# A change to a kernel

A Trainium2 kernel in raw Bass. Each change is traced through the code before it is run; then its result is given, and at the end why.

## The inputs

From the reference program:

~~~python
kernel_name = 'mk_adj_resnorm_d2_adj_r2_ce7e87'
~~~

The reference program's inputs, by name, type and shape:

~~~text
x: float32 [128, 128, 512]
adj: float32 [128, 128, 128]
L0_gnn_Wq: float32 [512, 512]
L0_gnn_Wk: float32 [512, 512]
L0_gnn_Wv: float32 [512, 512]
L0_gnn_Wo: float32 [512, 512]
L1_gnn_router_w: float32 [512, 4]
L1_gnn_router_b: float32 [4]
L1_gnn_expert_w: float32 [4, 512, 512]
L1_gnn_bn_gamma: float32 [4, 512]
L1_gnn_bn_beta: float32 [4, 512]
~~~

## The kernel

This version passes the check below. Parts that the changes do not touch are left out, as marked.

~~~python
from contextlib import ExitStack
import concourse.bass as bass
from concourse import mybir
F32 = mybir.dt.float32
F32R = mybir.dt.float32r
U32 = mybir.dt.uint32
ALU = mybir.AluOpType
ACT = mybir.ActivationFunctionType
AX_X = mybir.AxisListType.X
P = 128
HEADS = 16
EPS = 1e-5
BIG = 3.0e38
UNROLL = 4
KEPT_EVERY = UNROLL
SPAN = 4 * UNROLL
GROUP = 4
def passes(hi_a, lo_a, hi_b, lo_b):
    return ((hi_a, hi_b), (hi_a, lo_b), (lo_a, hi_b))
def is_kept(s):
    return s % KEPT_EVERY == KEPT_EVERY - 1 or s % SPAN == SPAN - 2
def kept_tile(kept, more_kept, s, quad, span):
    if s % SPAN == SPAN - 2:
        return more_kept[:, bass.ds(span, 1), :].rearrange("p a n -> p (a n)")
    return kept[:, bass.ds(quad, 1), :].rearrange("p a n -> p (a n)")
def attention_phase(nc, io, W_hi, W_lo, w_stage, expert_w_in, ident, ones, g_x1, adj_t, hand_over, kept, pair,
                    x1_dram, B, D):
    C = D // P
    HD = D // HEADS
    HC = P // HD
    HALF_SCALE = 0.5 * float(D) ** -0.5
    GN, HALF_N = GROUP * P, GROUP * P // 2
    UNITS = 2 * C // GROUP
    E = len(expert_w_in)
    HEAD_UNITS = 4 * C + UNITS
    TAIL = 2 * UNROLL
    Q, K, V, O = range(4)
    def columns(half):
        return slice(0, GN) if half is None else slice(half * HALF_N, (half + 1) * HALF_N)
    TAIL_UNITS = [(n, 0) for n in range(UNITS, 2 * C)] + [(n, 1) for n in range(UNITS, 2 * C)]
    TAIL_COUNTS = (2, 2, 2, 3, 3, 0, 0, 0)
    def units_so_far(t):
        if t < B - TAIL:
            return HEAD_UNITS + UNITS * t
        return HEAD_UNITS + UNITS * (B - TAIL) + sum(TAIL_COUNTS[:t - (B - TAIL)])
    def units_of_step(t, s, g, last):
        if not last:
            first = (s + 1) % UNROLL * UNITS
            par = (g + 1 + (s + 1) // UNROLL) % 2
            return [(HEAD_UNITS + UNITS * t + k, first + k, None, par) for k in range(UNITS)]
        m = units_so_far(t) - units_so_far(B - TAIL)
        return [(units_so_far(B - TAIL) + m + k, *TAIL_UNITS[m + k], 1)
                for k in range(TAIL_COUNTS[t - (B - TAIL)])]
    e_hi_done, e_lo_done, g_x1_in, g_adj_in, ones_done, x1_out, y_ps, ps_y, router, router_in, zeroed = hand_over
    with ExitStack() as ctx:
        def sb(name, shape, dt=F32):
            return ctx.enter_context(nc.sbuf_tensor(name, shape, dt))
        def sem(name):
            return ctx.enter_context(nc.semaphore(name))
        def heads_wide(at):
            return kept[:, at:at + C, :].rearrange("p a n -> p (a n)")
        neg_s, probs, probs_t = heads_wide(0), heads_wide(C), heads_wide(2 * C)
        x_nat, v_sb, x1 = kept[:, 12:16], kept[:, 16:20], kept[:, 20:24]
        xt_stage = kept[:, 24:28]
        res = kept[:, 28:30]
        adj_nat = kept[:, 30].rearrange("p (u n) -> p u n", u=UNROLL)
        qk = [(g_x1, w_stage[:, 0]), pair]
        expert_staged = [w_stage[:, 0], w_stage[:, 1], w_stage[:, 0], kept[:, 0:C]]
        staged = [w_stage[:, 0], w_stage[:, 1], x1, kept[:, 2 * C:3 * C]]
        def small(at, n):
            return kept[:, 31, at:at + n]
        xt_hi = sb("xt_hi", [P, 2, C, GN], F32R)
        xt_lo = sb("xt_lo", [P, 2, C, GN], F32R)
        o_hi = sb("o_hi", [P, C, P], F32R)
        o_lo = sb("o_lo", [P, C, P], F32R)
        neg_max = small(0 * HEADS, HEADS)
        row_sum = small(1 * HEADS, HEADS)
        abs_max = small(2 * HEADS, HEADS)
        inv_sum = small(3 * HEADS, HEADS)
        row_scale = small(4 * HEADS, HEADS)
        stats = sb("stats", [P, 2, 6])
        mean_var = sb("mean_var", [P, 2, 2])
        var_eps = sb("var_eps", [P, 2])
        rstd = small(5 * HEADS, 2)
        minus_half = small(6 * HEADS, 1)
        others = [ctx.enter_context(nc.psum_tensor(f"att_bank{i}", [P, D], F32)) for i in range(4)]
        bank = [ps_y[1][:, 0], ps_y[1][:, 1], others[0], others[1], ps_y[0][:, 0], ps_y[0][:, 1], others[2], others[3]]
        BANK_A, BANK_B, BANK_O, BANK_WO = 4, 5, 6, 7
        w_in = [sem(f"w_in{i}") for i in range(4)]
        w_hi_done, w_lo_done = sem("w_hi_done"), sem("w_lo_done")
        xt_first, xt_in = [sem(f"xt_first{i}") for i in range(2)], sem("xt_in")
        x_in = [sem(f"x_in{i}") for i in range(UNROLL)]
        adj_in = [sem(f"adj_in{i}") for i in range(UNROLL)]
        xt_hi_done, xt_lo_done = sem("xt_hi_done"), sem("xt_lo_done")
        qk_ps = sem("qk_ps")
        qk_done = [sem("qk_even_done"), sem("qk_odd_done")]
        v_ps, v_done = sem("v_ps"), sem("v_done")
        s_ps, min_done, abs_done = sem("s_ps"), sem("min_done"), sem("abs_done")
        exp_done, inv_done, scale_done = sem("exp_done"), sem("inv_done"), sem("scale_done")
        probs_done, pt_ps = sem("probs_done"), sem("pt_ps")
        pt_even, pt_odd = sem("pt_even"), sem("pt_odd")
        pv_ps, o_hi_done, o_lo_done, wo_ps = sem("pv_ps"), sem("o_hi_done"), sem("o_lo_done"), sem("wo_ps")
        res_done, stats_done, mv_done, ve_done = sem("res_done"), sem("stats_done"), sem("mv_done"), sem("ve_done")
        rstd_done, x1_done = sem("rstd_done"), sem("x1_done")
        const_done = sem("const_done")
        minima_begun, xt_turn = sem("minima_begun"), sem("xt_turn")
        stats_go = sem("stats_go")
        LAST = B - TAIL
        def for_steps(eng, body):
            with eng.Fori(0, LAST // TAIL) as i:
                for s in range(TAIL):
                    body(i * TAIL + s, s % UNROLL, i * 2 + s // UNROLL, s // UNROLL, False)
            for s in range(TAIL):
                body(LAST + s, s % UNROLL, (LAST + s) // UNROLL, s // UNROLL, True)
        def exists(step, last, ahead):
            return not last or step + ahead < B
        def place_of(t, k, last):
            return (units_so_far(t) + k) % 2 if last else k % 2
        block = ctx.enter_context(nc.Block())
        @block.sync
        def _(sp):
            def load_first_xt(half):
                at = columns(half)
                sp.dma_start(xt_stage[:, :, at], io["x_t"][0][:, :, at]).then_inc(xt_first[half], 16)
            def load_xt(group):
                sp.dma_start(xt_stage[:, :, :], io["x_t"][group]).then_inc(xt_in, 16)
            def load_w(n):
                sp.dma_start(staged[n], io["w"][n]).then_inc(w_in[n], 16)
            load_first_xt(0)
            load_w(Q)
            load_w(K)
            load_first_xt(1)
            sp.dma_start(adj_nat[:, 0], io["adj"][0]).then_inc(adj_in[0], 16)
            for n in (V, O):
                load_w(n)
            sp.wait_ge(xt_lo_done, 2)
            load_xt(1)
            for s in range(1, UNROLL):
                sp.dma_start(adj_nat[:, s], io["adj"][s]).then_inc(adj_in[s], 16)
            for s in range(UNROLL):
                sp.dma_start(x_nat[:, s], io["x"][s]).then_inc(x_in[s], 16)
            def load_expert_w(e, freed, count):
                sp.wait_ge(freed, count)
                sp.dma_start(expert_staged[e], io["expert_w"][e].rearrange("(c p) k -> p c k", p=P))\
                  .then_inc(expert_w_in[e], 16)
            def body(t, s, i, g, last):
                if s == 0 and not last:
                    sp.wait_ge(xt_lo_done, i * 2 + 4)
                    load_xt(i + 2)
                if exists(t, last, UNROLL):
                    sp.wait_ge(min_done, HEADS * (t + 1))
                    sp.dma_start(adj_nat[:, s], io["adj"][t + UNROLL]).then_inc(adj_in[s], 16)
                    sp.wait_ge(res_done, t + 2)
                    sp.dma_start(x_nat[:, s], io["x"][t + UNROLL]).then_inc(x_in[s], 16)
                if last and t == B - 2:
                    load_expert_w(2, e_lo_done, 1)
                    sp.wait_ge(exp_done, HEADS * B)
                    load_expert_w(3, abs_done, C * B)
                sp.wait_ge(x1_done, t + 1)
                sp.dma_start(x1_dram[i][:, s], x1[:, s]).then_inc(x1_out[s], 16)
                if last and t == B - 7:
                    sp.dma_start(router[:, 0:C * E].rearrange("p (c e) -> p c e", c=C),
                                 io["router_w"].rearrange("(c p) e -> p c e", p=P)).then_inc(router_in, 16)
                    sp.dma_start(router[0:1, C * E:C * E + E], io["router_b"].unsqueeze(0)).then_inc(router_in, 16)
                if last and t == B - 6:
                    load_expert_w(0, s_ps, B - 4)
                    load_expert_w(1, w_lo_done, 2)
                if last and t == B - UNROLL:
                    for n in range(UNROLL):
                        sp.wait_ge(x1_out[n], 32)
                        sp.dma_start(g_x1[:, n], x1_dram[0][:, n]).then_inc(g_x1_in[n], 16)
                        sp.dma_start(adj_t[:, n, 0:P], io["adj_t"][n]).then_inc(g_adj_in[n], 16)
            for_steps(sp, body)
        @block.tensor
        def _(pe):
            def qk_unit(u, half, par, b):
                c, which, at = u % C, u // C, columns(half)
                dst = bank[b][:, at]
                todo = [(w, x, k) for w, x in passes(W_hi, W_lo, xt_hi, xt_lo) for k in range(C)]
                for m, (w, x, k) in enumerate(todo):
                    mm = pe.matmul(dst, w[:, which, k, c * P:(c + 1) * P], x[:, par, k, at],
                                   start=m == 0, stop=m == len(todo) - 1)
                mm.then_inc(qk_ps, 1)
            def v_parts(par, j, b):
                todo = [(x, w, k) for x, w in passes(xt_hi, xt_lo, W_hi, W_lo) for k in range(C)]
                for m, (x, w, k) in enumerate(todo):
                    mm = pe.matmul(bank[b][:, :], x[:, par, k, j * P:(j + 1) * P], w[:, V, k, :],
                                   start=m == 0, stop=m == len(todo) - 1)
                    if m == len(todo) - 1:
                        mm.then_inc(v_ps, 1)
                    yield
            def scores(par, j):
                for c in range(C):
                    for r in range(HC):
                        rows = slice(r * HD, (r + 1) * HD)
                        mm = pe.matmul(bank[r][:, c * P:(c + 1) * P],
                                       qk[par][Q][rows, c, j * P:(j + 1) * P],
                                       qk[par][K][rows, c, j * P:(j + 1) * P], start=True, stop=True)
                mm.then_inc(s_ps, 1)
            for n in range(2 * C):
                if n == 0:
                    pe.wait_ge(xt_lo_done, 1)
                if n % C == 0:
                    pe.wait_ge(w_lo_done, n // C + 1)
                if n >= 2:
                    pe.wait_ge(qk_done[n % 2], n // 2)
                qk_unit(n, 0, 0, BANK_B - n % 2)
            for done in qk_done:
                pe.wait_ge(done, C)
            scores(0, 0)
            pe.wait_ge(w_lo_done, 3)
            for s in range(2):
                for _ in v_parts(0, s, BANK_B - s):
                    pass
            pe.wait_ge(xt_lo_done, 2)
            for n in range(2 * C, HEAD_UNITS):
                if n < 2 * C + 2:
                    pe.wait_ge(v_done, n - 2 * C + 1)
                else:
                    pe.wait_ge(qk_done[n % 2], n // 2)
                if n < 4 * C:
                    qk_unit(n - 2 * C, 1, 0, BANK_B - n % 2)
                else:
                    if n == 4 * C:
                        pe.wait_ge(xt_lo_done, 4)
                    qk_unit(n - 4 * C, None, 1, BANK_B - n % 2)
            pe.wait_ge(const_done, 3)
            def first_products(n, two):
                pe.wait_ge(g_x1_in[n], 16)
                pe.wait_ge(g_adj_in[n], 16)
                pe.wait_ge(ones_done, 2)
                for c in range(C):
                    at = c % 2 * (P + 1)
                    mm = pe.matmul(two[c // 2][:, at:at + P + 1], g_x1[:, n, c * P:(c + 1) * P], adj_t[:, n, 0:P + 1],
                                   start=True, stop=True)
                mm.then_inc(y_ps, 1)
            def spin(n, b=BANK_A):
                for m in range(n):
                    pe.matmul(bank[b][:, :], xt_hi[:, 1, 0, 0:P], xt_hi[:, 1, 0, :], start=True, stop=True)
            def body(t, s, i, g, last):
                def transposes(c):
                    pe.wait_ge(probs_done, 4 * t + c + 1)
                    for r in range(HC):
                        h = c * HC + r
                        mm = pe.transpose(bank[c][:, r * P:(r + 1) * P], probs[:, h * P:(h + 1) * P],
# ... lines 246 to 253 stand in the diff
                                       start=True, stop=True)
                    if c == C - 1:
                        mm.then_inc(pv_ps, 1)
                def some_values(n):
                    for _ in range(n):
                        next(values, None)
                if exists(t, last, 2):
                    pe.wait_ge(res_done, t + 1)
                    values = v_parts((g + (s + 2) // UNROLL) % 2, (s + 2) % UNROLL, BANK_WO)
                else:
                    values = iter(())
                pe.wait_ge(v_done, t + 1)
                chain_bound = last and t >= B - 2
                if chain_bound:
                    pe.wait_ge(qk_done[1], units_so_far(B - 1) // 2)
                for c in range(C):
# ... lines 270 to 283 stand in the diff
                    else:
                        pe.wait_ge(qk_done[place], HEAD_UNITS // 2 + t)
                    qk_unit(u, half, par, BANK_B - place)
                units = units_of_step(t, s, g, last)
                if s == UNROLL - 1 and not last:
                    pe.wait_ge(xt_lo_done, i * 2 + 6)
                for k, unit in enumerate(units[:1]):
                    next_unit(*unit, place_of(t, k, last))
                pe.wait_ge(w_lo_done, 4)
                if last and t == B - 1:
                    first_products(0, bank[BANK_A:BANK_B + 1])
                    first_products(1, bank[0:2])
                pe.wait_ge(o_lo_done, t + 1)
                if exists(t, last, 2):
                    pe.wait_ge(v_done, t + 3)
                else:
                    pe.wait_ge(res_done, t + 1)
                todo = [(a, w, k) for a, w in passes(o_hi, o_lo, W_hi, W_lo) for k in range(C)]
                for m, (a, w, k) in enumerate(todo):
                    mm = pe.matmul(bank[BANK_WO][:, :], a[:, k, :], w[:, O, k, :],
                                   start=m == 0, stop=m == len(todo) - 1)
                mm.then_inc(wo_ps, 1)
                for k, unit in enumerate(units[1:], 1):
                    next_unit(*unit, place_of(t, k, last))
            for_steps(pe, body)
            spin(16, 2)
        @block.scalar
        def _(act):
            def cut_w(n):
                act.wait_ge(w_in[n], 16)
                nc.scalar.activation(W_hi[:, n], staged[n], ACT.Copy).then_inc(w_hi_done, 1)
            def copy_qk(n, u, half, par):
                c, which, at = u % C, u // C, columns(half)
                act.wait_ge(qk_ps, n + 1)
                nc.scalar.activation(qk[par][which][:, c, at], bank[BANK_B][:, at], ACT.Copy,
                                     scale=HALF_SCALE if which == Q else 1.0).then_inc(qk_done[0], 1)
            def exps(t, heads):
                for h in heads:
                    act.wait_ge(min_done, HEADS * t + h + 1)
                    nc.scalar.activation(probs[:, h * P:(h + 1) * P], neg_s[:, h * P:(h + 1) * P],
                                         ACT.Exp, bias=neg_max[:, h:h + 1], scale=-1.0,
                                         accum_out=row_sum[:, h:h + 1]).then_inc(exp_done, 1)
            def copy_v(t, s, b):
                act.wait_ge(v_ps, t + 1)
                nc.scalar.activation(v_sb[:, s, :], bank[b][:, :], ACT.Copy).then_inc(v_done, 1)
            def cut_expert(e, freed, last_use):
                act.wait_ge(freed, last_use)
                act.wait_ge(expert_w_in[e], 16)
                nc.scalar.activation(W_hi[:, e], expert_staged[e], ACT.Copy).then_inc(e_hi_done, 1)
            cut_w(Q)
            cut_w(K)
            for n in range(8):
                if n == C:
                    act.wait_ge(w_lo_done, 1)
                    cut_w(V)
                if n % 2 == 0:
                    copy_qk(n, n, 0, 0)
            exps(0, range(0, 6))
            copy_v(0, 0, BANK_B)
            exps(0, range(6, 12))
            copy_v(1, 1, BANK_A)
            exps(0, range(12, HEADS))
            for n in range(2 * C, 4 * C, 2):
                copy_qk(n, n - 2 * C, 1, 0)
                if n == 3 * C - 2:
# ... lines 349 to 357 stand in the diff
                                     ACT.Copy).then_inc(o_hi_done, 1)
                if last and t >= B - 3:
                    e = t - (B - 3)
                    cut_expert(e, *((qk_ps, units_so_far(B - 1)) if e < V else (v_ps, B)))
                here = [(unit, k) for k, unit in enumerate(units_of_step(t, s, g, last)) if place_of(t, k, last) == 0]
                if exists(t, last, 1):
                    exps(t + 1, range(0, 3))
                if exists(t, last, 2):
                    copy_v(t + 2, (s + 2) % UNROLL, BANK_WO)
                for late, heads in ((False, range(3, 9)), (True, range(9, HEADS))):
                    if exists(t, last, 1):
                        exps(t + 1, heads)
                    for unit, k in here:
                        if late == (k > 0):
                            copy_qk(*unit)
            for_steps(act, body)
            cut_expert(O, wo_ps, B)
        @block.vector
        def _(dve):
            def cut_w(n):
                dve.wait_ge(w_hi_done, n + 1)
                nc.vector.tensor_tensor(W_lo[:, n], staged[n], W_hi[:, n].bitcast(F32),
                                        ALU.subtract).then_inc(w_lo_done, 1)
            def rest_of_expert(e):
                dve.wait_ge(e_hi_done, e + 1)
                nc.vector.tensor_tensor(W_lo[:, e], expert_staged[e], W_hi[:, e].bitcast(F32),
                                        ALU.subtract).then_inc(e_lo_done, 1)
            def cut_xt(par, half):
                at = columns(half)
                nc.vector.tensor_copy(xt_hi[:, par, :, at], xt_stage[:, :, at]).then_inc(xt_hi_done, 1)
            def copy_qk(n, u, half, par):
                c, which, at = u % C, u // C, columns(half)
                dve.wait_ge(qk_ps, n + 1)
                nc.vector.tensor_scalar(qk[par][which][:, c, at], bank[BANK_A][:, at],
                                        HALF_SCALE if which == Q else 1.0, None, ALU.mult).then_inc(qk_done[1], 1)
            def minima(t, s):
                dve.wait_ge(adj_in[s], (t - s) * 4 + 16)
                dve.sem_inc(minima_begun, 1)
                for h in range(HEADS):
                    c, r = h // HC, h % HC
                    nc.vector.tensor_tensor_reduce(neg_s[:, h * P:(h + 1) * P],
                                                   bank[r][:, c * P:(c + 1) * P], adj_nat[:, s],
                                                   -2.0, BIG, ALU.add, ALU.min,
                                                   neg_max[:, h:h + 1]).then_inc(min_done, 1)
            def largest(t, c):
                dve.wait_ge(min_done, HEADS * t + HC * (c + 1))
                heads = slice(c * HC, (c + 1) * HC)
                nc.vector.tensor_reduce(abs_max[:, heads],
                                        neg_s[:, c * D:(c + 1) * D].rearrange("p (h m) -> p h m", h=HC),
                                        AX_X, ALU.max, apply_absolute_value=True).then_inc(abs_done, 1)
            def inverse(t, c):
                heads = slice(c * HC, (c + 1) * HC)
                dve.wait_ge(exp_done, HEADS * t + HC * (c + 1))
                nc.vector.reciprocal(inv_sum[:, heads], row_sum[:, heads]).then_inc(inv_done, 1)
            def scales(t, c):
                heads = slice(c * HC, (c + 1) * HC)
                dve.wait_ge(inv_done, C * t + c + 1)
                dve.wait_ge(abs_done, C * t + c + 1)
                nc.vector.scalar_tensor_tensor(out=row_scale[:, heads], in0=abs_max[:, heads], scalar=0.0,
                                               in1=inv_sum[:, heads], op0=ALU.is_gt,
                                               op1=ALU.mult).then_inc(scale_done, 1)
            dve.sem_inc(res_done, 1)
            dve.wait_ge(xt_first[0], 16)
            cut_xt(0, 0)
            cut_w(Q)
            cut_w(K)
            dve.wait_ge(xt_first[1], 16)
            cut_xt(0, 1)
            for n in range(8):
                if n == C:
                    cut_w(V)
                if n % 2:
                    copy_qk(n, n, 0, 0)
            dve.wait_ge(xt_in, 16)
            for half in range(2):
                cut_xt(1, half)
            dve.wait_ge(s_ps, 1)
            minima(0, 0)
            for c in range(C):
                largest(0, c)
                inverse(0, c)
                scales(0, c)
            for n in range(2 * C + 1, 4 * C, 2):
# ... lines 441 to 452 stand in the diff
                    dve.wait_ge(v_ps, t + 2)
                    dve.sem_inc(xt_turn, 1)
                    dve.wait_ge(xt_in, i * 16 + 32)
                    for half in range(2):
                        cut_xt(g, half)
                if last and t >= B - 2:
                    rest_of_expert(t - (B - 2))
                dve.wait_ge(o_hi_done, t + 1)
                nc.vector.tensor_tensor(o_lo[:, :, :], bank[BANK_O][:, :].rearrange("p (c n) -> p c n", c=C),
                                        o_hi[:, :, :].bitcast(F32), ALU.subtract).then_inc(o_lo_done, 1)
                if more:
                    dve.wait_ge(s_ps, t + 2)
                    minima(t + 1, (s + 1) % UNROLL)
                    largest(t + 1, 0)
                    inverse(t + 1, 0)
                    scales(t + 1, 0)
                    largest(t + 1, 1)
                    inverse(t + 1, 1)
                    scales(t + 1, 1)
                    largest(t + 1, 2)
                here = [(unit, k) for k, unit in enumerate(units_of_step(t, s, g, last)) if place_of(t, k, last) == 1]
                for unit, k in here:
                    if k == 0:
                        copy_qk(*unit)
                if more:
                    inverse(t + 1, 2)
                    scales(t + 1, 2)
                    largest(t + 1, 3)
                    inverse(t + 1, 3)
                    scales(t + 1, 3)
                if last and t == B - 1:
                    rest_of_expert(V)
                dve.wait_ge(wo_ps, t + 1)
                dve.wait_ge(x_in[s], i * 16 + 16)
                nc.vector.tensor_tensor(res[:, s % 2], bank[BANK_WO][:, :], x_nat[:, s],
                                        ALU.add).then_inc(res_done, 1)
                dve.wait_ge(res_done, t + 2)
                nc.vector.bn_stats(stats[:, s % 2], res[:, s % 2]).then_inc(stats_done, 1)
                dve.wait_ge(stats_done, t + 1)
                dve.sem_inc(stats_go, 1)
                nc.vector.bn_aggr(mean_var[:, s % 2], stats[:, s % 2]).then_inc(mv_done, 1)
                dve.wait_ge(mv_done, t + 1)
                nc.vector.tensor_scalar(var_eps[:, s % 2:s % 2 + 1], mean_var[:, s % 2, 1:2], EPS, None,
# ... lines 496 to 501 stand in the diff
                dve.wait_ge(rstd_done, t + 1)
                dve.wait_ge(x1_out[s], i * 16 + 16)
# ... lines 504 to 511 stand in the diff
            for s in range(UNROLL):
                pool.sem_inc(x1_out[s], 16)
            nc.gpsimd.memset(ones[:, :], 1.0).then_inc(ones_done, 1)
            nc.gpsimd.memset(adj_t[:, :, P:P + 1], 1.0).then_inc(ones_done, 1)
            nc.gpsimd.memset(minus_half[:, :], -0.5).then_inc(const_done, 1)
            nc.gpsimd.memset(ident[:, :], 0.0).then_inc(const_done, 1)
            pool.wait_ge(const_done, 2)
            nc.gpsimd.affine_select(out=ident[:, :], in_=ident[:, :], compare_op=ALU.not_equal, fill=1.0,
                                    base=0, pattern=[[-1, P]], channel_multiplier=1).then_inc(const_done, 1)
            def xt_low(count, par, half):
                at = columns(half)
                pool.wait_ge(xt_hi_done, count)
                nc.gpsimd.tensor_tensor(xt_lo[:, par, :, at], xt_stage[:, :, at], xt_hi[:, par, :, at].bitcast(F32),
                                        ALU.subtract).then_inc(xt_lo_done, 1)
            def normalise(t, c):
                pool.wait_ge(scale_done, C * t + c + 1)
                part = probs[:, c * D:(c + 1) * D].rearrange("p (h m) -> p h m", h=HC)
                by = row_scale[:, c * HC:(c + 1) * HC].unsqueeze(2).to_broadcast([P, HC, P])
                nc.gpsimd.tensor_tensor(part, part, by, ALU.mult).then_inc(probs_done, 1)
            for n in range(4):
                xt_low(n + 1, n // 2, n % 2)
            for c in range(C):
                normalise(0, c)
            def body(t, s, i, g, last):
                if s == 2 and not last:
                    for half in range(2):
                        xt_low(i * 2 + 5 + half, g, half)
                if last and t == B - 2:
                    pool.wait_ge(s_ps, B)
                    for half in pair:
                        nc.gpsimd.memset(half[:, :, :], 0.0).then_inc(zeroed, 1)
                if exists(t, last, 1):
                    normalise(t + 1, 0)
                    normalise(t + 1, 1)
                    normalise(t + 1, 2)
                    normalise(t + 1, 3)
                pool.wait_ge(ve_done, t + 1)
                nc.gpsimd.tensor_tensor(rstd[:, s % 2:s % 2 + 1], var_eps[:, s % 2:s % 2 + 1],
                                        minus_half[:, :], ALU.pow).then_inc(rstd_done, 1)
            for_steps(pool, body)
def expert_phase(nc, io, W_hi, W_lo, w_stage, expert_w_in, ones, expert_row, kept, more_kept, out_sum, out_sq,
                 x1, adj_t, hand_over, x1_dram, y_dram, B, D, E):
    e_hi_done, e_lo_done, x1_in, adj_in, ones_done, x1_out, y_ps, ps_y, router, router_in, zeroed = hand_over
    C = D // P
    HALF = C // 2
    ROUNDS = SPAN // UNROLL
    with ExitStack() as ctx:
        def sb(name, shape, dt=F32):
            return ctx.enter_context(nc.sbuf_tensor(name, shape, dt))
        def sem(name):
            return ctx.enter_context(nc.semaphore(name))
        def y_of(s):
            both = ps_y[s % 2][:, :, 0:HALF * (P + 1)].rearrange("p b (c n) -> p b c n", c=HALF)
            return both[:, :, :, 0:P], both[:, :, :, P:P + 1]
        def halves_of(ring, s):
            return ring[:, s].rearrange("p (b c n) -> p b c n", b=2, c=HALF)
        router_w = router[:, 0:C * E].rearrange("p (c e) -> p c e", c=C)
        router_b = router[0:1, C * E:C * E + E]
        y_hi, y_lo = sb("y_hi", [P, UNROLL, D], F32R), sb("y_lo", [P, UNROLL, D], F32R)
        products = sb("products", [P, 2, E, C])
        part_score = sb("part_score", [P, 2, E])
        scores = sb("scores", [1, 2, 8])
        best = sb("best", [1, 2, 8])
        best_at = sb("best_at", [1, 2, 8], U32)
        out = sb("g_out", [P, UNROLL, D])
        sq = sb("g_sq", [P, 2, D])
        ps_scores = ctx.enter_context(nc.psum_tensor("ps_scores", [P, 2, E], F32))
        ps_o = [ctx.enter_context(nc.psum_tensor(f"ps_o{i}", [P, D], F32)) for i in range(2)]
        out_stored = [sem(f"out_stored{i}") for i in range(UNROLL)]
        y_hi_done, y_lo_done = sem("y_hi_done"), sem("y_lo_done")
        products_done, part_done = sem("products_done"), sem("part_done")
        scores_ps = sem("scores_ps")
        scores_done, best_done, best_at_done = sem("scores_done"), sem("best_done"), sem("best_at_done")
        expert_done = sem("expert_done")
        route_go = sem("route_go")
        out_ps, out_done, sq_done = sem("out_ps"), sem("out_done"), sem("sq_done")
        filled, sum_done, sqsum_done = sem("filled"), sem("acc_sum_done"), sem("acc_sq_done")
        def for_steps(eng, body):
            def rounds(i, last):
                for n in range(ROUNDS):
# ... lines 592 to 621 left out
        def _(pe):
            def y_product(t, s, rnd):
# ... lines 624 to 626 left out
                for c in range(C):
                    dst = ps_y[s % 2][:, c // HALF, c % HALF * (P + 1):(c % HALF + 1) * (P + 1)]
                    mm = pe.matmul(dst, x1[:, s, c * P:(c + 1) * P], adj_t[:, s, 0:P + 1], start=True, stop=True)
                mm.then_inc(y_ps, 1)
# ... lines 631 to 638 left out
            def out_product(t, s, e, after_one_pass):
# ... lines 640 to 644 left out
                for m, (a, w, k) in enumerate(todo):
                    if m == C:
                        after_one_pass()
                    mm = pe.matmul(ps_o[p][:, :], a[:, s, k * P:(k + 1) * P], w[:, k, :],
                                   start=m == 0, stop=m == len(todo) - 1)
                mm.then_inc(out_ps, 1)
# ... lines 651 to 672 left out
        def _(act):
# ... lines 674 to 678 left out
            def body(t, s, i, last, ends, place, span):
# ... lines 680 to 682 left out
                if is_kept(place):
                    dst = kept_tile(kept, more_kept, place, i, span)
                else:
                    act.wait_ge(out_stored[s], stores_ahead(s, place, span) * 16 + 16)
                    act.wait_ge(sum_done, t + 1)
                    dst = out[:, s]
                nc.scalar.activation(dst, ps_o[s % 2][:, :], ACT.Copy).then_inc(out_done, 1)
# ... lines 690 to 762 left out
def norm_phase(nc, io, ident, ones, expert_row, kept, more_kept, out_sum, out_sq, x1_dram, y_dram, out_dram, B, D, E):
    C = D // P
# ... lines 765 to 769 left out
    SUMS = 4
    LOW = slice(32, 64)
    HIGH_LOW = LOW.stop
    with ExitStack() as ctx:
# ... lines 774 to 800 left out
        ps_sums = ctx.enter_context(nc.psum_tensor("ps_sums", [2 * E, D], F32))
        ps_cols = ctx.enter_context(nc.psum_tensor("ps_cols", [P, C, 2 * E], F32))
        ps_z = [ctx.enter_context(nc.psum_tensor(f"ps_z{i}", [P, D], F32)) for i in range(SUMS)]
# ... lines 804 to 857 left out
        def _(pe):
            pe.wait_ge(into_done, 2)
            for w, acc in enumerate((out_sum, out_sq)):
                for e in range(E):
                    n = w * E + e
                    mm = pe.matmul(ps_sums[:, :], sum_into[:, 2 * E - 1 - n:4 * E - 1 - n], acc[:, e, :], start=n == 0, stop=n == 2 * E - 1)
            mm.then_inc(sums_ps, 1)
# ... lines 865 to 867 left out
            for c in range(C):
                mm = pe.transpose(ps_cols[:, c, :], sums_sb[:, c * P:(c + 1) * P], ident[0:2 * E, 0:2 * E])
            mm.then_inc(cols_ps, 1)
            for m in range(18):
                pe.matmul(ps_z[0][:, 0:P], ident[:, :], ident[:, :], start=True, stop=True)
            pe.wait_ge(cols_done, 1)
            pe.transpose(ps_col_t, cols[:, :, :, :].rearrange("p a w n -> p (a w n)"),
                         ident[:, :]).then_inc(col_t_ps, 1)
# ... lines 876 to 879 left out
            for e in range(E):
                if e == E - 1:
                    pe.wait_ge(mul_done, 1)
                for c in range(C):
                    mm = pe.matmul(row_banks[2 * e % 6][:, c * P:(c + 1) * P], mul_from[:, e * C + c, :],
                                   col_t[:, :], start=True, stop=True)
                mm.then_inc(rows_ps, 1)
                if e == E - 1:
                    pe.wait_ge(add_done, 1)
                for c in range(C):
                    mm = pe.matmul(row_banks[(2 * e + 1) % 6][0:HIGH_LOW, c * P:(c + 1) * P],
                                   add_from[:, e * C + c, :, :].rearrange("k h m -> k (h m)"),
                                   col_t[:, :], start=True, stop=True)
                mm.then_inc(rows_ps, 1)
# ... lines 894 to 896 left out
            def body(t, s, i, last):
# ... lines 898 to 900 left out
                dst = ps_z[s % SUMS][:, :]
                pe.matmul(dst, ident[:, :], y_tile(s, i), start=True, stop=False)
                pe.matmul(dst, pick[:, :], add_row[:, bass.ds(e, 1), :].rearrange("p a n -> p (a n)"),
# ... lines 904 to 906 left out
        def _(dve):
# ... lines 908 to 922 left out
            of_mul = [ident[0:HIGH_LOW, at:at + N].unsqueeze(2).to_broadcast([HIGH_LOW, N, P]) for at in (0, LOW.start)]
            nc.vector.tensor_tensor(mul_from[:, :, :], of_mul[0], of_mul[1], ALU.add).then_inc(mul_from_done, 1)
            for h, at in enumerate((N, LOW.start + N)):
                nc.vector.tensor_copy(add_from[:, :, h, :], ident[0:HIGH_LOW, at:at + N].unsqueeze(2)
# ... lines 927 to 1040 left out
def build(nc, io, out_dram, B, D, E):
    C = D // P
    x1_dram = nc.dram_tensor("x1_scratch", [B // UNROLL, P, UNROLL, D], F32, kind="Internal").ap()
    y_dram = nc.dram_tensor("y_scratch", [B // UNROLL, P, KEPT_EVERY - 1, D], F32, kind="Internal").ap()
    with ExitStack() as ctx:
# ... lines 1046 to 1049 left out
        ident = sb("ident", [P, P])
# ... lines 1051 to 1064 left out
        with ExitStack() as cut:
            adj_t = cut.enter_context(nc.sbuf_tensor("adj_t", [P, UNROLL, P + 8], F32))
# ... lines 1067 to 1069 left out
            g_x1 = cut.enter_context(nc.sbuf_tensor("g_x1", [P, UNROLL, D], F32))
            ps_y = [cut.enter_context(nc.psum_tensor(f"ps_y{i}", [P, 2, D], F32)) for i in range(2)]
            hand_over = e_hi_done, e_lo_done, g_x1_in, g_adj_in, ones_done, x1_out, y_ps, ps_y, router, router_in, zeroed
            attention_phase(nc, io, W_hi, W_lo, w_stage, expert_w_in, ident, ones, g_x1, adj_t, hand_over, kept, (out_sum, out_sq),
# ... lines 1074 to 1076 left out
        norm_phase(nc, io, ident, ones, expert_row, kept, more_kept, out_sum, out_sq, x1_dram, y_dram, out_dram, B, D, E)
# ... lines 1078 to 1083 left out
    B, n, D = x.shape
    E = L1_gnn_expert_w.shape[0]
    C = D // P
# ... lines 1087 to 1110 left out
~~~

## The check

Each version is built for the chip and then run in the instruction-level simulator with its race detector on. The run must end, and the outputs must be finite and agree with the reference within bounds. A version can fail by a data race, a semaphore race, a deadlock, NaN or inf, wrong values, a read of memory that it has not written, or a refusal by the build. The simulator fills memory that was never written with NaN and refuses most reads of bytes that still belong to an earlier tile. The race detector takes semaphore waits and drains, with what follows from them, as order. Queue order serves between TensorE's matmuls and transposes, except in the row-tile case below; on another engine it does not order a compute instruction's write after an earlier compute instruction's read, whatever the distance. It also counts as data races, when nothing orders them, two engines on one PSUM bank and 32-partition quadrant, reads included; two matmuls from different row tiles of one tiling mode into one bank and quadrant; and two Pool instructions in which different Q7 cores both read or both write the same 16 partitions, the cores being counted from each operand's start partition. A wait on an engine's compute instruction covers its earlier compute instructions. Most reads of SBUF or PSUM bytes last written under another tensor's name are refused, padding included.

## Change 1, to the kernel above

~~~diff
--- before.py
+++ after.py
@@ -246,8 +246,13 @@
                                           ident[:, :])
                     mm.then_inc(pt_ps, 1)
                 def weighted_values(c):
-                    pe.wait_ge(pt_odd if c % 2 else pt_even, 2 * t + c // 2 + 1)
+                    if c % 2:
+                        pe.wait_ge(pt_odd, 2 * t + c // 2 + 1)
+                    else:
+                        pe.wait_ge(pt_even, 3 * t + c // 2 + 1)
                     for r in range(HC):
+                        if c == C - 1 and r == HC // 2:
+                            pe.wait_ge(pt_even, 3 * t + 3)
                         h = c * HC + r
                         mm = pe.matmul(bank[BANK_O][r * HD:(r + 1) * HD, c * P:(c + 1) * P],
                                        v_sb[:, s, h * HD:(h + 1) * HD], probs_t[:, h * P:(h + 1) * P],
@@ -270,14 +275,13 @@
                     if chain_bound:
                         spin((7 if t == B - 2 else 10, 3, 4, 2)[c] if c != 2 or t == B - 1 else 3)
                     transposes(c)
-                some_values(6)
                 for c in range(C):
                     weighted_values(c)
                 if exists(t, last, 1):
                     for n, done in enumerate(qk_done):
                         pe.wait_ge(done, HEAD_UNITS // 2 + t if not last else (units_so_far(t) + 1 - n) // 2)
                     scores((g + (s + 1) // UNROLL) % 2, (s + 1) % UNROLL)
-                some_values(6)
+                some_values(3 * C)
                 def next_unit(n, u, half, par, place):
                     if last:
                         pe.wait_ge(qk_done[place], n // 2)
@@ -349,9 +353,9 @@
                     cut_w(O)
             copy_qk(4 * C, 0, None, 1)
             def body(t, s, i, g, last):
-                for c in (1, 3):
+                for c, n in ((1, D), (3, D // 2)):
                     act.wait_ge(pt_ps, 4 * t + c + 1)
-                    nc.scalar.activation(probs_t[:, c * D:(c + 1) * D], bank[c][:, :],
+                    nc.scalar.activation(probs_t[:, c * D:c * D + n], bank[c][:, 0:n],
                                          ACT.Copy).then_inc(pt_odd, 1)
                 act.wait_ge(pv_ps, t + 1)
                 nc.scalar.activation(o_hi[:, :, :], bank[BANK_O][:, :].rearrange("p (c n) -> p c n", c=C),
@@ -441,12 +445,13 @@
                 copy_qk(n, n - 2 * C, 1, 0)
                 if n == 3 * C - 1:
                     cut_w(O)
-            def copy_pt(t, c):
+            def copy_pt(t, c, skip=0):
                 dve.wait_ge(pt_ps, 4 * t + c + 1)
-                nc.vector.tensor_copy(probs_t[:, c * D:(c + 1) * D], bank[c][:, :]).then_inc(pt_even, 1)
+                nc.vector.tensor_copy(probs_t[:, c * D + skip:(c + 1) * D], bank[c][:, skip:D]).then_inc(pt_even, 1)
             copy_pt(0, 0)
             copy_qk(4 * C + 1, 1, None, 1)
             copy_pt(0, 2)
+            copy_pt(0, 3, D // 2)
             def body(t, s, i, g, last):
                 more = exists(t, last, 1)
                 if s == 2 and not last:
@@ -496,6 +501,8 @@
                                         ALU.add).then_inc(ve_done, 1)
                 if more:
                     copy_pt(t + 1, 0)
+                    copy_pt(t + 1, 2)
+                    copy_pt(t + 1, 3, D // 2)
                 for unit, k in here:
                     if k > 0:
                         copy_qk(*unit)
@@ -504,8 +511,6 @@
                 nc.vector.tensor_scalar(x1[:, s], res[:, s % 2], mean_var[:, s % 2, 0:1],
                                         rstd[:, s % 2:s % 2 + 1], ALU.subtract,
                                         ALU.mult).then_inc(x1_done, 1)
-                if more:
-                    copy_pt(t + 1, 2)
             for_steps(dve, body)
         @block.gpsimd
         def _(pool):
~~~

### Trace

1. The hunks, in order.
- H1, PE `weighted_values`: even `c` waits `pt_even >= 3*t + c//2 + 1`, odd `c` keeps `pt_odd >= 2*t + c//2 + 1`. A new wait `pt_even >= 3*t + 3` sits before `r == HC//2` of `c == C-1`. It touches `probs_t`, `v_sb` and `bank[BANK_O]`.
- H2, PE body: `some_values(6)` before the weighted values is removed, and the later call becomes `some_values(3 * C)`. It touches `bank[BANK_WO]` and `v_ps`.
- H3, ACT body: chunk 1 is copied whole, chunk 3 only `bank[3][:, 0:D//2]` into `probs_t[:, 3D:3D + D//2]`. Each copy increments `pt_odd`.
- H4, DVE: `copy_pt` gains `skip`. The prologue adds `copy_pt(0, 3, D // 2)`, which reads `bank[3][:, D//2:D]` and increments `pt_even`.
- H5, DVE body: `copy_pt(t+1, 2)` and `copy_pt(t+1, 3, D//2)` follow `copy_pt(t+1, 0)` directly.
- H6, DVE body: the `copy_pt(t+1, 2)` after the `x1` write is removed.

2. Sizes. `normalise` is called for chunks 0 to 3 and `probs_done` is waited at `4 * t + c + 1`, so C = 4, D = 512, HD = 32, HC = 4, UNITS = 2, HEAD_UNITS = 18. A `[P, 512]` fp32 PSUM tile is 2048 bytes per partition, exactly one bank. `bank[3]` is `others[1]`, the tensor `att_bank1`.

3. Count of `pt_even` (H1, H4 to H6). DVE now increments three times per step, for chunks 0, 2 and the upper half of 3.
- The prologue gives 1, 2, 3. The body of step t, when `more` holds, gives 3t+4, 3t+5, 3t+6 for step t+1.
- PE at t = 0 waits 1 (c = 0), 2 (c = 2), 3 (c = 3, r = 2). At t = 1 it waits 4, 5, 6. At t = 10 it waits 31, 32, 33, supplied by DVE body 9.
- At t = B-1 it waits 3B-2, 3B-1, 3B, supplied by body B-2, where `exists(B-2, True, 1)` is true.
- Only DVE increments this semaphore, so each value names one copy. The counts match.

4. Count of `pt_odd` (H3). ACT still increments twice per step. PE waits 2t+1 for c = 1 and 2t+2 for c = 3, unchanged.

5. Coverage of `probs_t` chunk 3. ACT writes columns 1536 to 1791, DVE writes 1792 to 2047. Heads 12 and 13 (r = 0, 1) read 1536 to 1791 after `pt_odd >= 2t+2`. Heads 14 and 15 (r = 2, 3) read 1792 to 2047 after `pt_even >= 3t+3`. Every column is written before it is read, and the two SBUF writes are disjoint. Slices match in shape: 256 columns on each side of both copies, PSUM source and SBUF destination, legal for ScalarE and VectorE.

6. The two readers of `bank[3]`, step 0.
- PE `transposes(3)` writes all of `bank[3]` and its last transpose brings `pt_ps` to 4.
- ACT: `act.wait_ge(pt_ps, 4 * t + c + 1)` with c = 3 is `pt_ps >= 4`, then it reads `bank[3][:, 0:256]` on 128 partitions.
- DVE: `copy_pt(0, 3, 256)` waits `dve.wait_ge(pt_ps, 4 * t + c + 1)`, also `pt_ps >= 4`, then reads `bank[3][:, 256:512]` on 128 partitions.
- Both reads are ordered after the PE write. Is either ordered after the other?

7. What DVE has waited on before that read. The prologue holds `exp_done` up to 16, `s_ps >= 1`, `qk_ps` up to 18 (`copy_qk(17, ...)`), `w_hi_done` up to 4 and `pt_ps` up to 4. The ACT instructions behind these (`exps(0, ...)`, `cut_w(O)`, the head `copy_qk` calls) all come before ACT's body. Through PE, `pt_ps >= 4` carries what PE waited on before `transposes(3)`: `probs_done >= 4`, `v_done >= 1`, head `qk_done` values. None of these follows ACT's chunk 3 copy, which itself waits for `pt_ps >= 4`. DVE never waits on `pt_odd`.

8. The other direction. Before its chunk 3 copy ACT waits only `pt_ps >= 2` and `pt_ps >= 4` in the body, and it never waits on `pt_even`. PE first waits `pt_even >= 3` inside `weighted_values(3)`, after `pt_ps` has reached 4, so no chain leads from the DVE copy to the ACT copy. The two reads are unordered.

9. Does disjointness of columns save them? The Trainium skill, page "PSUM — Partial Sum Buffer", states that two engines on one bank and 32-partition quadrant collide, a ScalarE read with a VectorE read included, and at disjoint columns of the bank as well. The check counts two engines on one bank and quadrant as a data race, reads included. Both copies span all four quadrants of `att_bank1`. The race stands at t = 0. Before the change, banks 0 and 2 had DVE as the only copier at this point and banks 1 and 3 had ACT.

10. Later steps. ACT body t+1 waits `pt_ps >= 4(t+1)+4`, and DVE `copy_pt(t+1, 3, 256)` in body t waits the same value. The same unordered pair recurs for every step up to B-1.

11. Deadlock test for H5. DVE now waits `pt_ps >= 4(t+1)+4` before the later `copy_qk` (k > 0), before the `rstd_done` wait and before the `x1` write.
- PE reaches `transposes` of step t+1 after `res_done >= t+2` (DVE, earlier in body t; PE waits for it there only where `exists(t+1, last, 2)` holds), `v_done >= t+2`, and `probs_done >= 4(t+1)+4` (Pool `normalise(t+1, 3)`, needing `scales(t+1, 3)`, earlier in DVE body t, and placed before Pool's `ve_done` wait).
- PE finishes body t through `next_unit`, waiting `qk_done[place] >= 9 + t`, which copies of step t-1 supply. In the tail it waits `n // 2`, met by unit n-2. For a step with three units, unit k = 2 needs unit k = 0, copied early on its engine.
- `chain_bound` at t+1 = B-2 waits `qk_done[1] >= units_so_far(B-1)//2` before the transposes. This would cycle if DVE body B-3 held late units, but `TAIL_COUNTS[5]` is 0, so it holds none. No cycle forms.

12. H2. `v_parts` yields 3·C = 12 times, and `some_values(12)` issues all twelve, the last with `v_ps`. They follow `pe.wait_ge(res_done, t + 1)`, so `bank[BANK_WO]` has been read. `pe.wait_ge(v_done, t + 3)` before the output projection is met by ACT `copy_v(t+2)`, which waits `v_ps >= t+3`. DVE's `v_ps >= t+2` at s = 2 refers to the previous step. No wait leaves with the removed call.

13. Reuse of `bank[3]` by `scores`. It follows `pt_odd >= 2t+2` and `pt_even >= 3t+3` on PE, so both readers are done. DVE's rewrite of `probs_t` for step t+1 follows `pt_ps` of step t+1, which comes after step t's weighted values in PE order.

14. Weighing. Counts, coverage and progress hold. The one fault is certain on every schedule, since no wait links the ACT read and the DVE read of `bank[3]`. The forecast is a data race by PSUM bank conflict, met at step 0 between the ACT chunk 3 copy and `copy_pt(0, 3, D // 2)`.

Verdict before the run: it fails with a data race (chance of passing: 3 in 100).

### Result

The version failed with a data race.

~~~text
PsumBankConflict: PSUM bank conflict (core 0): Activation READ(att_bank1) and the earlier DVE READ(att_bank1) both use PSUM bank 5, partitions 0-31, and nothing orders them: the earlier instruction is DVE instruction #64 and engine Activation is only synchronized with DVE instructions through #60.
Prior Instruction I-3844 : DVE TensorCopy wait:S[pt_ps]>=4 out=[dt.float32@kept_set+5888:[[16384, 128], [1, 256]]] in=[dt.float32@att_bank1_set+256:[[512, 128], [1, 256]]]  update:S[pt_even]++1
Current Instruction I-2747 : ACT Activation wait:S[pt_ps]>=R[Activation_tmp_2744] out=[dt.float32@kept_set+5632:[[16384, 128], [1, 256]]] in=[dt.float32@att_bank1_set:[[512, 128], [1, 256]], 0, 1, 0] func=ActivationFunctionType.Copy  update:S[pt_odd]++1
~~~

## Trying a fix

Steps 6 to 9 found it: DVE instruction #64 is `copy_pt(0, 3, D // 2)` at `att_bank1_set+256`, and ACT I-2747, synchronized through #60, reads the lower half. One read must wait for the other; making DVE wait on `pt_odd` follows ACT's existing order and covers every step.

~~~diff
--- before.py
+++ after.py
@@ -448,4 +448,6 @@
             def copy_pt(t, c, skip=0):
                 dve.wait_ge(pt_ps, 4 * t + c + 1)
+                if skip:
+                    dve.wait_ge(pt_odd, 2 * t + 2)
                 nc.vector.tensor_copy(probs_t[:, c * D + skip:(c + 1) * D], bank[c][:, skip:D]).then_inc(pt_even, 1)
             copy_pt(0, 0)
~~~

ACT's second `pt_odd` increment of step t is its chunk 3 copy, so `2 * t + 2` orders the DVE read after it. The new risk is a deadlock: DVE body t now waits for ACT body t+1. ACT needs only PE work up to `transposes(3)`, earlier DVE work and expert loads begun at B-6, so no cycle appears. An ordering formerly lent by the moved copy could still be missing. Chance of passing: 88 in 100.

The patched version passed the check.

The run confirms that the wait orders the two reads and that no deadlock or second fault follows in the simulator; the patched version was not run on a chip. It cures the fault: the two engines no longer read the bank at the same time. It gives up the overlap of the two half copies: DVE's half starts only after ACT's. A wait on `pt_even` before ACT's chunk 3 copy is another place, untested.

## Why change 1 failed

Two engines may not use one PSUM bank and 32-partition quadrant at once, reads and disjoint columns included. The check states this, and so does the Trainium skill, "PSUM — Partial Sum Buffer". That page says colliding readers raise an error and mostly get wrong data, so a chip is harmed whenever the copies overlap (not run). Before the change ACT alone copied `bank[3]`.

The trace in hindsight. Steps 6 to 9 decided it. The failing run reports only the bank conflict, so it settles nothing about steps 11 to 13. The patched version keeps the `3 * t` counts of `pt_even`, the earlier DVE copies and `some_values(3 * C)`, so in the simulator it bears out steps 3, 11 and 12, with one more wait than step 11 weighed. The trace named no second fault, and none showed.

To carry over. When a PSUM evacuation is split between ScalarE and VectorE, check that the two parts lie in different banks or quadrants, or that one engine waits on the other, directly or through a chain of waits. Disjoint columns and a shared wait on the producer do not order two readers.
